# A change to a kernel

A Trainium2 kernel in raw Bass. Each change is traced through the code before it is run; then its result is given, and at the end why.

## The inputs

From the reference program:

~~~python
kernel_name = 'mk_vit_tower_postln_d4_tok_img768_r4_67d91d'
~~~

The reference program's inputs, by name, type and shape:

~~~text
x: float32 [32, 3, 84, 84]
L0_tok_a1_n1g: float32 [147]
L0_tok_a1_n1b: float32 [147]
L0_tok_a1_kqvw: float32 [147, 192]
L0_tok_a1_kqvb: float32 [192]
L0_tok_a1_projw: float32 [64, 64]
L0_tok_a1_projb: float32 [64]
L0_tok_a1_n2g: float32 [64]
L0_tok_a1_n2b: float32 [64]
L0_tok_a1_w1: float32 [64, 64]
L0_tok_a1_b1: float32 [64]
L0_tok_a1_w2: float32 [64, 64]
L0_tok_a1_b2: float32 [64]
L0_tok_a1_w: float32 [32, 64]
L0_tok_a2_n1g: float32 [576]
L0_tok_a2_n1b: float32 [576]
L0_tok_a2_kqvw: float32 [576, 192]
L0_tok_a2_kqvb: float32 [192]
L0_tok_a2_projw: float32 [64, 64]
L0_tok_a2_projb: float32 [64]
L0_tok_a2_n2g: float32 [64]
L0_tok_a2_n2b: float32 [64]
L0_tok_a2_w1: float32 [64, 64]
L0_tok_a2_b1: float32 [64]
L0_tok_a2_w2: float32 [64, 64]
L0_tok_a2_b2: float32 [64]
L0_tok_a2_w: float32 [32, 64]
L0_tok_proj_w: float32 [576, 192]
L0_tok_proj_b: float32 [192]
L0_attn_qkv_w: float32 [576, 192]
L0_attn_proj_w: float32 [192, 192]
L0_attn_proj_b: float32 [192]
L0_attn_rpe_w: float32 [16, 8]
L0_ffn_ln1_w: float32 [192]
L0_ffn_ln2_w: float32 [192]
L0_ffn_c_attn_w: float32 [576, 192]
L0_ffn_c_proj_w: float32 [192, 192]
L0_ffn_w_g: float32 [8, 192]
L0_ffn_c_fc: float32 [8, 192, 768]
L0_ffn_c_proj_e: float32 [8, 768, 192]
L1_attn_w_qkv: float32 [576, 192]
L1_attn_w_proj: float32 [192, 192]
L1_attn_b_proj: float32 [192]
L1_ffn_ln1_g: float32 [192]
L1_ffn_ln1_b: float32 [192]
L1_ffn_in_w: float32 [576, 192]
L1_ffn_in_b: float32 [576]
L1_ffn_out_w: float32 [192, 192]
L1_ffn_out_b: float32 [192]
L1_ffn_mlp_w1: float32 [192, 768]
L1_ffn_mlp_b1: float32 [768]
L1_ffn_mlp_w2: float32 [768, 192]
L1_ffn_mlp_b2: float32 [192]
L1_ffn_ln2_g: float32 [192]
L1_ffn_ln2_b: float32 [192]
L1_ffn_gate_w: float32 [4, 192]
L1_ffn_gate_b: float32 [4]
L1_ffn_exp_w1: float32 [4, 192, 768]
L1_ffn_exp_b1: float32 [4, 768]
L1_ffn_exp_w2: float32 [4, 768, 192]
L1_ffn_exp_b2: float32 [4, 192]
L2_attn_Wq: float32 [192, 768]
L2_attn_Wk: float32 [192, 768]
L2_attn_Wv: float32 [192, 384]
L2_attn_Wg: float32 [192, 384]
L2_attn_Wo: float32 [384, 192]
L2_attn_gn_weight: float32 [384]
L2_attn_gn_bias: float32 [384]
L2_ffn_w_fc: float32 [192, 6144]
L2_ffn_w_proj: float32 [6144, 192]
L2_ffn_w_gate: float32 [192, 8]
L3_attn_w_in: float32 [576, 192]
L3_attn_w_out: float32 [192, 192]
L3_ffn_phi: float32 [64, 16, 192]
L3_ffn_ln_g: float32 [64, 192]
L3_ffn_ln_b: float32 [64, 192]
L3_ffn_w1: float32 [64, 192, 384]
L3_ffn_b1: float32 [64, 384]
L3_ffn_w2: float32 [64, 384, 192]
L3_ffn_b2: float32 [64, 192]
~~~

## The kernel

This version passes the check below. Parts that the changes do not touch are left out, as marked.

~~~python
from contextlib import ExitStack
import numpy as np
import concourse.bass as bass
from concourse import mybir
F32 = mybir.dt.float32
BF16 = mybir.dt.bfloat16
U32 = mybir.dt.uint32
ACT = mybir.ActivationFunctionType
ALU = mybir.AluOpType
AX = mybir.AxisListType.X
ABSMAX = bass.bass_isa.ReduceOp.absmax
IMAGES, TOK, FEAT = 32, 36, 192
GI = 3
GROUPS = -(-IMAGES // GI)
GT = GI * TOK
ALL = GROUPS * GT
F0, F1 = 128, FEAT - 128
HEADS, HD = 12, 16
CH, HPC = 4, 3
CF = HPC * HD
RH, RQK, RV = 6, 128, 64
EPS = 1e-5
SPANS = [(0, 4), (4, 4), (8, 3)]
NEG = -1e30
class Stage:
    def __init__(self, k, name):
        self.k, self.nc, self.name = k, k.nc, f"{name}_{k.count}"
        k.count += 1
        self.sems, self.ctx, self.n_banks = [], ExitStack(), 0
    def __enter__(self):
        return self
    def sb(self, name, shape, dt=F32):
        return self.ctx.enter_context(self.nc.sbuf_tensor(f"{self.name}_{name}", shape, dt))
    def banks(self, n, dt=F32):
        self.n_banks += n
        return [self.ctx.enter_context(self.nc.psum_tensor(f"{self.name}_bank{self.n_banks - n + i}", [128, 2048 // (4 if dt == F32 else 2)], dt))
                for i in range(n)]
    def sem(self, name):
        s = self.nc.alloc_semaphore(f"{self.name}_{name}")
        self.sems.append(s)
        return s
    def block(self):
        return self.nc.Block()
    def __exit__(self, *e):
        if e[0] is None:
            self.nc.clear_and_free_semaphores(self.sems)
            self.nc.all_engine_barrier()
        self.ctx.close()
class Kernel:
    def __init__(self, nc, t, ctx):
        self.nc, self.t, self.count = nc, t, 0
        def sb(name, shape):
            return ctx.enter_context(nc.sbuf_tensor(name, shape, F32))
        self.h = sb("h", [128, GROUPS, FEAT])
        self.r = sb("r", [128, GROUPS, FEAT])
        self.hT0 = sb("hT0", [128, ALL])
        self.hT1 = sb("hT1", [64, ALL])
        self.ident = sb("ident", [128, 128])
        self.ones = sb("ones", [1, 128])
        self.eps = sb("eps", [128, 1])
        self.coef = sb("coef", [128, GROUPS, 8])
# ... lines 62 to 66 left out
                def _(pool):
                    pool.memset(self.ident[:], 0.0).then_inc(cleared, 1)
                    pool.memset(self.ones[:], 1.0)
                    pool.memset(self.eps[:], EPS)
                    pool.memset(self.h[:], 0.0)
                    pool.memset(self.r[:], 0.0)
                    pool.wait_ge(cleared, 1)
                    pool.affine_select(out=self.ident[:], in_=self.ident[:], compare_op=ALU.not_equal, fill=1.0,
                                       base=0, pattern=[[-1, 128]], channel_multiplier=1)
# ... lines 76 to 94 left out
            def _(sp):
                if params:
                    sp.wait_ge(cleared, 2)
                for v, col in params:
                    rows = v.rearrange("(p o) -> p o", o=1)
                    sp.dma_start(affine[0:F0, col:col + 1], rows[0:F0]).then_inc(affine_in, 16)
                    sp.dma_start(affine[0:F1, col + 2:col + 3], rows[F0:FEAT]).then_inc(affine_in, 16)
# ... lines 102 to 130 left out
            def _(act):
                if normalise:
                    act.wait_ge(mv_ready, GROUPS)
                    act.activation(std[0:GT, :], mv[0:GT, :, 1], ACT.Sqrt, bias=k.eps[0:GT, :]).then_inc(std_ready, 1)
                act.wait_ge(cleared, 2)
                if params:
                    act.wait_ge(affine_in, 32 * len(params))
                for s, (g0, n) in enumerate(spans):
                    act.wait_ge(turned, s + 1)
                    act.activation(k.hT0[:, g0 * GT:(g0 + n) * GT], bank0[s][:, 0:n * GT], ACT.Identity,
                                   scale=affine[:, 0:1], bias=affine[:, 1:2])
            @block.tensor
            def _(pe):
                for s, (g0, n) in enumerate(spans):
                    for g in range(g0, g0 + n):
                        at = slice((g - g0) * GT, (g - g0 + 1) * GT)
                        if normalise:
                            pe.wait_ge(z_ready, g + 1)
                        pe.transpose(bank0[s][:, at], dst[0:GT, g, 0:F0], k.ident[0:GT, 0:GT])
                        last = pe.transpose(bank1[s][0:F1, at], dst[0:GT, g, F0:FEAT], k.ident[0:GT, 0:GT])
                    last.then_inc(turned, 1)
def attention_stage(k, name, scale, w_qkv, w_proj, resid, out, b_qkv=None, b_proj=None, causal=False, rpe=None):
    KEYS = HEADS * TOK
    NB = rpe[1] if rpe else 0
    QC, QH = 2, HEADS // 2
    QF = QH * HD
    with Stage(k, name) as st:
# ... lines 158 to 176 left out
        B = st.banks(8)
# ... lines 178 to 408 left out
def load_stage(k, src):
    with Stage(k, "load") as st:
        done = st.sem("done")
        with st.block() as block:
            @block.sync
            def _(sp):
                for g in range(GROUPS):
                    n = min(GT, IMAGES * TOK - g * GT)
                    sp.dma_start(k.h[0:n, g, :], src[g * GT:g * GT + n, :]).then_inc(done, 16)
                sp.wait_ge(done, 16 * GROUPS)
# ... lines 419 to 425 left out
            def _(sp):
                whole = IMAGES * TOK // GT
                sp.dma_start(flat[0:whole * GT, :].rearrange("(g p) f -> p g f", p=GT), src[0:GT, 0:whole, :]).then_inc(stored, 16)
                rest = IMAGES * TOK - whole * GT
                sp.dma_start(flat[whole * GT:, :], src[0:rest, whole, :]).then_inc(stored, 16)
                sp.wait_ge(stored, 32)
def buckets():
    side = int(TOK ** 0.5)
    alpha, beta, gamma = 1.9, 3.8, 15.2
    at = np.stack(np.meshgrid(np.arange(side), np.arange(side), indexing="ij"), -1).reshape(-1, 2).astype(np.float64)
    dis = np.round(np.sqrt(((at[:, None, :] - at[None, :, :]) ** 2).sum(-1)))
    far = np.minimum(np.round(alpha + np.log(np.maximum(dis, 1e-9) / alpha) / np.log(gamma / alpha) * (beta - alpha)), beta).astype(np.int64)
    b = np.where(dis <= alpha, np.round(dis).astype(np.int64), far)
    return b - b.min()
def shape_constants():
# ... lines 441 to 443 left out
    c["causal_mask"] = np.tile(np.where(np.tril(np.ones((TOK, TOK))) > 0, 0.0, NEG), (GI, 1))
    b = buckets()
    nb = int(b.max()) + 1
    c["rpe_onehot"] = np.tile((b[:, None, :] == np.arange(nb)[None, :, None]), (GI, 1, 1))
    c["expert_number"] = np.tile(np.arange(8), (GT, 1))
# ... lines 449 to 459 left out
    c["rotary"] = np.tile(np.stack(tables, 1), (GI, 1, 1, 1))
# ... lines 461 to 468 left out
def gate_stage(k, name, coef, w_gate, b_gate=None, capacity=None):
    E, LANES, BEST = w_gate.shape[1], 8, 2
# ... lines 471 to 484 left out
        before = st.sb("before", [GT, GROUPS, LANES])
# ... lines 486 to 495 left out
            def _(sp):
                sp.dma_start(w0[:], w_gate[0:F0, :]).then_inc(loaded, 16)
                sp.dma_start(w1[:], w_gate[F0:FEAT, :]).then_inc(loaded, 16)
                sp.dma_start(number[:], k.t["expert_number"]).then_inc(loaded, 16)
                if b_gate is not None:
                    sp.dma_start(row[:], b_gate.rearrange("(o n) -> o n", o=1)).then_inc(loaded, 16)
                if capacity is not None:
                    sp.dma_start(earlier[:], k.t["earlier"]).then_inc(loaded, 16)
# ... lines 504 to 521 left out
            def _(act):
                act.wait_ge(step, 2)
                act.activation(odds[:], gap[:], ACT.Exp).then_inc(odds_ready, 1)
# ... lines 525 to 570 left out
def experts_stage(k, name, acc, w1, b1, w2, b2, func, coef=None, start=None):
    E, HID = w1.shape[0], w1.shape[2]
    FT = HID // 128
    TILES = FT * len(SPANS)
    HB, OB = 4, 4
    PAR = 2 if E > 1 else 1
    with Stage(k, name) as st:
# ... lines 578 to 585 left out
        HC, OC, AC = HB, 2 * GROUPS, GROUPS
        n_w = 3 + (b2 is not None)
        def turns(eng, body):
            if E == 1:
                body(0, 0, 0)
            else:
                with eng.Fori(0, E // PAR) as turn:
                    for par in range(PAR):
                        body(turn * PAR + par, par, turn)
        with st.block() as block:
            @block.sync
            def _(sp):
                if b1 is not None:
                    sp.dma_start(b1s[:], b1).then_inc(b1_in, 16)
                def load(e, par, turn):
                    sp.wait_ge(out_made, GROUPS * (e + 1))
                    for dst, src in ((w1a[:, par:par + 1, :], w1[bass.ds(e, 1), 0:F0, :].rearrange("e p n -> p e n")),
                                     (w1b[:, par:par + 1, :], w1[bass.ds(e, 1), F0:FEAT, :].rearrange("e p n -> p e n")),
                                     (w2s[:, par, :, :], w2[bass.ds(e, 1), :, :].rearrange("e (f p) n -> p (e f) n", p=128))):
                        sp.dma_start(dst, src).then_inc(weights_in[par], 16)
                    if b2 is not None:
                        sp.dma_start(b2s[:, par, :], b2[bass.ds(e, 1), :]).then_inc(weights_in[par], 16)
                turns(sp, load)
# ... lines 609 to 611 left out
                def hidden(e, par, s):
                    g0, cnt = SPANS[s]
                    for f in range(FT):
                        n = s * FT + f
                        pe.wait_ge(hid_taken, e * TILES + n + 1)
                        o, at = hbank[(par * TILES + n) % HB][:, 0:cnt * GT], slice(g0 * GT, (g0 + cnt) * GT)
                        pe.matmul(o, w1a[:, par, f * 128:(f + 1) * 128], k.hT0[:, at], start=True, stop=False)
                        pe.matmul(o, w1b[:, par, f * 128:(f + 1) * 128], k.hT1[:, at], start=False, stop=True).then_inc(hid_made, 1)
# ... lines 620 to 632 left out
                def expert(e, par, turn):
                    pe.wait_ge(weights_in[par], (turn + 1) * 16 * n_w)
                    hidden(e, par, 0)
                    hidden(e, par, 1)
                    output(e, par, 0)
                    hidden(e, par, 2)
                    output(e, par, 1)
                    output(e, par, 2)
# ... lines 641 to 648 left out
                def expert(e, par, turn):
                    act.wait_ge(out_made, GROUPS * (e + 1))
                    for s, (g0, cnt) in enumerate(SPANS):
                        for f in range(FT):
                            n = s * FT + f
                            act.wait_ge(hid_made, e * TILES + n + 1)
                            act.sem_inc(passed, 1)
                            bias = b1s[:, bass.ds(e, 1), f:f + 1].rearrange("p a b -> p (a b)")
                            act.activation(hid[:, par, f, g0 * GT:(g0 + cnt) * GT], hbank[(par * TILES + n) % HB][:, 0:cnt * GT],
                                           func, bias=bias).then_inc(hid_taken, 1)
# ... lines 659 to 668 left out
                def expert(e, par, turn):
                    for g in range(GROUPS):
                        dve.wait_ge(out_made, e * GROUPS + g + 1 + OC)
                        dve.wait_ge(added, e * GROUPS + g + 1)
                        o, a = obank[g % OB][0:GT, 0:FEAT], acc[0:GT, g, :]
                        if coef is None:
                            dve.tensor_tensor(a, o, a, ALU.add).then_inc(added, 1)
                        else:
                            dve.scalar_tensor_tensor(a, o, coef[0:GT, g, bass.ds(e, 1)], a, ALU.mult, ALU.add).then_inc(added, 1)
                turns(dve, expert)
def retention_stage(k, name, w_q, w_k, w_v, w_g, w_o, gn_w, gn_b, resid, out):
    HH = RH // 2
    QW, VW = HH * RQK, RH * RV
    CT = VW // 128
    with Stage(k, name) as st:
# ... lines 684 to 695 left out
        O = st.sb("O", [GT, GROUPS, VW])
# ... lines 697 to 700 left out
        OT = st.sb("OT", [128, 2, CT, GT])
        B = st.banks(8)
# ... lines 703 to 908 left out
def quantized_attention_stage(k, name, w_qkv, w_proj, x, out):
    QMAX, MAGIC, LEAST = 127.0, 1.5 * 2.0 ** 23, 1e-8
    WI, WO, X, Q, KK, V, S, PR, C, Y, N = range(11)
    SLOTS = 16
    KEYS = HEADS * TOK
    REAL = IMAGES * TOK
    REST = REAL - (GROUPS - 1) * GT
# ... lines 916 to 918 left out
    with Stage(k, name) as st:
# ... lines 920 to 939 left out
        B = st.banks(8)
# ... lines 941 to 955 left out
        PAIRS = IMAGES // 2
        with st.block() as block:
            @block.sync
            def _(sp):
                sp.dma_start(w0[:], w_qkv[0:F0, :]).then_inc(weights_in, 16)
                sp.dma_start(w1[:], w_qkv[F0:FEAT, :]).then_inc(weights_in, 16)
                sp.dma_start(wp[:], w_proj.rearrange("(c p) n -> p c n", p=CF)).then_inc(weights_in, 16)
                sp.dma_start(hm[:], k.t["head_mask"]).then_inc(masks_in, 16)
                sp.dma_start(vmask[:], k.t["value_mask"]).then_inc(masks_in, 16)
            @block.gpsimd
            def _(pool):
                def reduce(q):
                    pool.wait_ge(local_ready, q + 1)
                    pool.partition_all_reduce(top[:, q:q + 1], peaks[:, q:q + 1], 128, ABSMAX).then_inc(top_ready, 1)
# ... lines 970 to 1062 left out
                def link(ins):
                    steps[0] += 1
                    ins.then_inc(chain, 1)
                    dve.wait_ge(chain, steps[0])
                def local(q):
                    dve.drain().then_inc(chain, 1)
                    steps[0] += 1
                    dve.wait_ge(chain, steps[0])
                    dve.tensor_reduce(low[:, q:q + 1], lows[:, q, :], AX, ALU.min)
                    link(dve.tensor_reduce(peaks[:, q:q + 1], parts[:, q, :], AX, ALU.max))
                    dve.scalar_tensor_tensor(peaks[:, q:q + 1], low[:, q:q + 1], -1.0, peaks[:, q:q + 1], ALU.mult, ALU.max).then_inc(local_ready, 1)
                def extremes(rows, q, slot, src, axes):
                    dve.tensor_reduce(parts[0:rows, q, slot:slot + 1], src, axes, ALU.max)
                    dve.tensor_reduce(lows[0:rows, q, slot:slot + 1], src, axes, ALU.min)
                def scales(q, units):
                    dve.wait_ge(top_ready, q + 1)
                    u = unit[:, q:q + 1]
                    if len(units) == 1:
                        link(dve.tensor_copy(u, scale[:, units[0]:units[0] + 1]))
                    elif len(units) == 2:
                        link(dve.tensor_tensor(u, scale[:, units[0]:units[0] + 1], scale[:, units[1]:units[1] + 1], ALU.mult))
                    link(dve.tensor_tensor(real[:, q:q + 1], top[:, q:q + 1], u, ALU.mult))
                    link(dve.tensor_scalar(scale[:, q:q + 1], real[:, q:q + 1], LEAST, 1.0 / QMAX, ALU.max, ALU.mult))
                    link(dve.reciprocal(back[:, q:q + 1], scale[:, q:q + 1]))
                    link(dve.tensor_tensor(inv[:, q:q + 1], back[:, q:q + 1], u, ALU.mult))
                def rounding(dst, src, q, p):
                    return dve.tensor_scalar(dst, src, inv[0:p, q:q + 1], MAGIC, ALU.mult, ALU.add)
# ... lines 1090 to 1270 left out
def soft_experts_stage(k, name, phi_t, ln_g_t, ln_b_t, w1, b1, w2, b2, h, out):
    NE, D, HID = w1.shape
    SP = phi_t.shape[1] // NE
    SLOTS = NE * SP
    ET = 128 // SP
    TILES = NE // ET
    FT = HID // 128
    ROWS = IMAGES * SP
    RT, RB = ROWS // 128, 128 // SP
    REAL = IMAGES * TOK
    YB = -(-GROUPS // 2)
    MB = 3
    WB = 3
    PAIRS = IMAGES // 2
# ... lines 1285 to 1287 left out
    with Stage(k, name) as st:
# ... lines 1289 to 1296 left out
        CT = st.sb("CT", [128, TILES, REAL])
        DT = out[:].rearrange("p g f -> p (g f)")[:, 0:REAL]
# ... lines 1299 to 1308 left out
        C = Ys[:].rearrange("p i f -> p (i f)")[0:GT, 0:4 * SLOTS].rearrange("p (g s) -> p g s", s=SLOTS)
        CTm = st.sb("CTm", [128, MB * GI * GT + GT])
        Y = h[0:GT]
        B = st.banks(8)
# ... lines 1313 to 1334 left out
                def load(n):
                    wb = n % WB
                    if n >= WB:
                        sp.wait_ge(out_made, RT * (n - WB + 3))
                    for dst, src in ((w1a[:, wb, :], w1[n, 0:F0, :]), (w1b[:, wb, :], w1[n, F0:FEAT, :]),
                                     (w2s[:, wb, :, :], w2[n].rearrange("(f p) n -> p f n", p=128)),
                                     (b2s[:, wb, :], b2[n:n + 1, :].broadcast_to([128, D]))):
                        sp.dma_start(dst, src).then_inc(w_in[wb], 16)
# ... lines 1343 to 1361 left out
                def rstd_of(t):
                    for p in range(PAIRS):
                        pool.wait_ge(x_var, PAIRS * t + p + 1)
                        pool.tensor_scalar(rstd[:, 2 * p:2 * p + 2], mv[:, 2 * p:2 * p + 2, 1], EPS, None, ALU.add).then_inc(x_eps, 1)
                        pool.wait_ge(x_eps, PAIRS * t + p + 1)
                        pool.tensor_tensor(rstd[:, 2 * p:2 * p + 2], rstd[:, 2 * p:2 * p + 2], half[:].broadcast_to([128, 2]), ALU.pow).then_inc(x_rstd, 1)
# ... lines 1368 to 1405 left out
                def logits(t, s):
                    slots, (g0, cnt) = slice(t * 128, (t + 1) * 128), SPANS[s]
                    w, at = width(g0, cnt), slice(g0 * GT, g0 * GT + width(g0, cnt))
                    if s:
                        pe.wait_ge(d_shifted, 3 * t + s)
                    pe.matmul(B[3][:, 0:w], phi0[:, slots], k.hT0[:, at], start=True, stop=False)
                    pe.matmul(B[3][:, 0:w], phi1[:, slots], k.hT1[:, at], start=False, stop=True).then_inc(lt_made, 1)
                def turn_weights(t, s):
                    g0, cnt = SPANS[s]
                    pe.wait_ge(d_ready, 3 * t + s + 1)
                    pe.wait_ge(d_shifted, 3 * (t + 1))
                    if s:
                        pe.wait_ge(dt_ready, 3 * t + s)
                    for g in range(g0, g0 + cnt):
                        m = rows_of(g)
                        last = pe.transpose(B[3][0:m, (g - g0) * 128:(g - g0 + 1) * 128], DT[:, g * GT:g * GT + m], k.ident[:])
                    last.then_inc(d_turned, 1)
# ... lines 1423 to 1450 left out
                def first(t, e):
                    n, wb = t * ET + e, (t * ET + e) % WB
                    pe.wait_ge(w_in[wb], 16 * 4 * (n // WB + 1))
                    pe.wait_ge(scaled, 2 * n + 2)
                    for f in range(FT):
                        fs = slice(f * 128, (f + 1) * 128)
                        pe.wait_ge(hid_taken, FT * n + f + 1)
                        pe.matmul(B[f][:, 0:ROWS], w1a[:, wb, fs], XT0[:, e, :], start=True, stop=False)
                        pe.matmul(B[f][:, 0:ROWS], w1b[:, wb, fs], XT1[:, e, :], start=False, stop=True).then_inc(hid_made, 1)
                def second(t, e):
                    n, par = t * ET + e, e % 2
                    pe.wait_ge(hid_taken, FT * n + FT + FT)
                    for r in range(RT):
                        pe.wait_ge(ys_taken, RT * n + r + 1)
                        o = B[4 + r][:, 0:FEAT]
                        for f in range(FT):
                            last = pe.matmul(o, hid[:, par, f, r * 128:(r + 1) * 128], w2s[:, n % WB, f, :], start=(f == 0), stop=(f == FT - 1))
                        last.then_inc(out_made, 1)
# ... lines 1469 to 1509 left out
            def _(act):
                act.sem_inc(hid_taken, FT)
                act.wait_ge(phi_sum, 2)
                for n, f in enumerate((F0, F1)):
                    act.activation(norm[0:f, n, 1], norm[0:f, n, 0], ACT.Sqrt, bias=tiny[0:f]).then_inc(phi_std, 1)
                for s in range(GROUPS + 2):
                    if s < GROUPS:
                        act.wait_ge(c_peak, s + 1)
                        if s >= 4:
                            act.wait_ge(c_turned, s - 3)
                        for hf in range(2):
                            act.activation(C[:, s % 4, hf * 512:(hf + 1) * 512], B[2 * (s % 2) + hf][0:GT, 0:512], ACT.Exp, bias=cneg[:, s, :],
                                           accum_out=csum[:, s, hf:hf + 1]).then_inc(c_exped, 1)
                    g = s - 2
                    if 0 <= g < GROUPS:
                        act.wait_ge(c_turned, g + 1)
                        m = rows_of(g)
                        for q in range(2):
                            last = act.activation(CT[:, 4 * q:4 * q + 4, g * GT:g * GT + m],
                                                  B[4 + 2 * (g % 2) + q][:, 0:4 * GT].rearrange("p (a t) -> p a t", t=GT)[:, :, 0:m], ACT.Copy)
                        last.then_inc(ct_ready, 1)
                def exponentials(t, s):
                    g0, cnt = SPANS[s]
                    at = slice(g0 * GT, g0 * GT + width(g0, cnt))
                    act.wait_ge(d_shifted, 3 * t + s + 1)
                    act.activation(DT[:, at], DT[:, at], ACT.Exp).then_inc(d_exped, 1)
                def weights(t, s):
                    if t and s == 0:
                        act.wait_ge(x_made, PAIRS * t)
                    g0, cnt = SPANS[s]
                    act.wait_ge(d_turned, 3 * t + s + 1)
                    whole = cnt if rows_of(g0 + cnt - 1) == GT else cnt - 1
                    last = act.activation(Dt[:, g0:g0 + whole, :].rearrange("p g s -> p (g s)"), B[3][0:GT, 0:whole * 128], ACT.Copy)
                    if whole < cnt:
                        m = rows_of(g0 + whole)
                        last = act.activation(Dt[0:m, g0 + whole, :], B[3][0:m, whole * 128:cnt * 128], ACT.Copy)
                    last.then_inc(dt_ready, 1)
                def front(t):
                    for q in range(PAIRS // 2):
                        act.wait_ge(z_turned, PAIRS * t + 2 * q + 2)
                        for XT, bank, f in ((XT0, B[4 + q % 2], F0), (XT1, B[6 + q % 2], F1)):
                            r, b0 = 4 * q // RB, 4 * q % RB
                            for b in range(4):
                                last = act.activation(XT[:].rearrange("d e (r p b) -> d e r p b", r=RT, b=RB)[:, :, r, :, b0 + b],
                                                      bank[0:f, b * 128:(b + 1) * 128].rearrange("d (e p) -> d e p", p=SP), ACT.Copy)
                        last.then_inc(xt_ready, 1)
                def experts(t):
                    for e in range(ET):
                        n, par = t * ET + e, e % 2
                        act.wait_ge(out_made, RT * (n + 1))
                        for f in range(FT):
                            act.wait_ge(hid_made, FT * n + f + 1 + 2 * FT)
                            act.activation(hid[:, par, f, :], B[f][:, 0:ROWS], ACT.Gelu, bias=b1s[:, n, f:f + 1]).then_inc(hid_taken, 1)
                        if t + 1 < TILES and 1 <= e < 4:
                            exponentials(t + 1, e - 1)
                        if t + 1 < TILES and e >= 5:
                            weights(t + 1, e - 5)
                for s in range(3):
                    exponentials(0, s)
                for s in range(3):
                    weights(0, s)
                front(0)
                for t in range(TILES):
                    experts(t)
                    if t + 1 < TILES:
                        front(t + 1)
            @block.vector
            def _(dve):
                steps = [0]
                def link(ins):
                    steps[0] += 1
                    ins.then_inc(chain, 1)
                    dve.wait_ge(chain, steps[0])
                dve.sem_inc(ys_taken, RT)
                dve.memset(tiny[:], 1e-6)
                dve.wait_ge(phi_in, 32)
                by_slot = lambda a: a.rearrange("p (n s) -> p s n", s=SP)
                for n, (f, phi, square) in enumerate(((F0, phi0, XT0), (F1, phi1, XT1))):
                    sq = square[:].rearrange("p e r -> p (e r)")[:, 0:SLOTS]
                    link(dve.tensor_tensor(sq, phi[:], phi[:], ALU.mult))
                    dve.tensor_reduce(norm[0:f, n, 0], by_slot(sq), AX, ALU.add).then_inc(phi_sum, 1)
                for n, (f, phi) in enumerate(((F0, phi0), (F1, phi1))):
                    dve.wait_ge(phi_std, n + 1)
                    link(dve.reciprocal(norm[0:f, n, 0], norm[0:f, n, 1]))
                    p3 = phi[:].rearrange("p (n s) -> p n s", s=SP)
                    dve.tensor_tensor(p3, p3, norm[0:f, n, 0, None].broadcast_to([f, NE, SP]), ALU.mult).then_inc(phi_ready, 1)
                for s in range(GROUPS + 1):
                    if s < GROUPS:
                        for hf in range(2):
                            dve.wait_ge(c_made, 2 * s + hf + 1)
                            last = dve.tensor_reduce(cmax[:, s, hf:hf + 1], B[2 * (s % 2) + hf][0:GT, 0:512], AX, ALU.max)
                        link(last)
                        link(dve.tensor_tensor(cneg[:, s, :], cmax[:, s, 0:1], cmax[:, s, 1:2], ALU.max))
                        dve.tensor_scalar(cneg[:, s, :], cneg[:, s, :], -1.0, None, ALU.mult).then_inc(c_peak, 1)
                    g = s - 1
                    if 0 <= g < GROUPS:
                        dve.wait_ge(c_exped, 2 * g + 2)
                        link(dve.tensor_tensor(call[:, g, :], csum[:, g, 0:1], csum[:, g, 1:2], ALU.add))
                        link(dve.reciprocal(cinv[:, g, :], call[:, g, :]))
                        dve.tensor_scalar(C[:, g % 4, :], C[:, g % 4, :], cinv[:, g, :], None, ALU.mult).then_inc(c_ready, 1)
                image = lambda a, n: a.rearrange("p (i t) -> p i t", t=TOK)
                def shift(t, s):
                    g0, cnt = SPANS[s]
                    w = width(g0, cnt)
                    at, im, n = slice(g0 * GT, g0 * GT + w), slice(g0 * GI, g0 * GI + w // TOK), w // TOK
                    if t and s == 0:
                        dve.wait_ge(d_turned, 3 * t)
                    dve.wait_ge(lt_made, 3 * t + s + 1)
                    link(dve.tensor_reduce(dmax[:, im], image(B[3][:, 0:w], n), AX, ALU.max))
                    dve.tensor_tensor(image(DT[:, at], n), image(B[3][:, 0:w], n), dmax[:, im, None].broadcast_to([128, n, TOK]),
                                      ALU.subtract).then_inc(d_shifted, 1)
                def share(t, s):
                    g0, cnt = SPANS[s]
                    w = width(g0, cnt)
                    at, im, n = slice(g0 * GT, g0 * GT + w), slice(g0 * GI, g0 * GI + w // TOK), w // TOK
                    dve.wait_ge(d_exped, 3 * t + s + 1)
                    link(dve.tensor_reduce(dsum[:, im], image(DT[:, at], n), AX, ALU.add))
                    link(dve.reciprocal(dinv[:, im], dsum[:, im]))
                    dve.tensor_tensor(image(DT[:, at], n), image(DT[:, at], n), dinv[:, im, None].broadcast_to([128, n, TOK]), ALU.mult).then_inc(d_ready, 1)
                def front(t):
                    for s in range(PAIRS + 2):
                        if s < PAIRS:
                            dve.wait_ge(x_made, PAIRS * t + s + 1)
                            for i in range(2):
                                last = dve.bn_stats(stats[:, (2 * s + i) % 8, :], B[s % 4][:, i * FEAT:(i + 1) * FEAT])
                            last.then_inc(x_stats, 1)
                            dve.wait_ge(x_stats, PAIRS * t + s + 1)
                            for i in range(2):
                                last = dve.bn_aggr(mv[:, 2 * s + i, :], stats[:, (2 * s + i) % 8, :])
                            last.then_inc(x_var, 1)
                        p = s - 2
                        if 0 <= p < PAIRS:
                            dve.wait_ge(x_rstd, PAIRS * t + p + 1)
                            if PAIRS * t + p >= 4:
                                dve.wait_ge(z_turned, PAIRS * t + p - 3)
                            for i in range(2):
                                last = dve.tensor_scalar(z[:, p % 4, i, :], B[p % 4][:, i * FEAT:(i + 1) * FEAT], mv[:, 2 * p + i, 0:1],
                                                         rstd[:, 2 * p + i:2 * p + i + 1], ALU.subtract, ALU.mult)
                            last.then_inc(z_ready, 1)
                def prepare(t, e):
                    n = t * ET + e
                    dve.wait_ge(xt_ready, PAIRS // 2 * (t + 1))
                    for XT, ln in ((XT0, lnp0), (XT1, lnp1)):
                        dve.tensor_scalar(XT[:, e, :], XT[:, e, :], ln[:, 0, n:n + 1], ln[:, 1, n:n + 1], ALU.mult, ALU.add).then_inc(scaled, 1)
                def outputs(t, e):
                    n, par = t * ET + e, e % 2
                    dve.wait_ge(w_in[n % WB], 16 * 4 * (n // WB + 1))
                    dve.wait_ge(ys_moved[par], 16 * RT * (ET // 2 * t + e // 2 + 1))
                    for r in range(RT):
                        dve.wait_ge(out_made, RT * n + r + 1 + 2 * RT)
                        dve.tensor_tensor(ys[:, par, r, :], B[4 + r][:, 0:FEAT], b2s[:, n % WB, :], ALU.add).then_inc(ys_taken, 1)
                dve.wait_ge(params_in, 96)
                for s in range(3):
                    shift(0, s)
                for s in range(3):
                    share(0, s)
                front(0)
                for t in range(TILES):
                    if t == TILES - 1:
                        dve.wait_ge(d_turned, 3 * TILES)
                        for g in range(GROUPS):
                            dve.tensor_reduce(out[0:GT, g, :], xm[:, g].rearrange("p j f -> p f j"), AX, ALU.add).then_inc(h_back, 1)
                    prepare(t, 0)
                    prepare(t, 1)
                    for e in range(ET):
                        if e + 2 < ET:
                            prepare(t, e + 2)
                        outputs(t, e)
                        if t + 1 < TILES and e < 3:
                            shift(t + 1, e)
                        if t + 1 < TILES and 2 <= e < 5:
                            share(t + 1, e - 2)
                    if t + 1 < TILES:
                        front(t + 1)
                    for q in range(YB):
                        n = min(2, GROUPS - 2 * q)
                        y, bank = Y[:, 2 * q:2 * q + n, :], B[q][0:GT, 0:n * FEAT].rearrange("p (g f) -> p g f", f=FEAT)
                        dve.wait_ge(y_made, GROUPS * t + 2 * q + n)
                        if t == 0:
                            dve.wait_ge(xm_ready, GI)
                            dve.tensor_copy(y, bank).then_inc(y_added, 1)
                        else:
                            dve.wait_ge(y_added, YB * (t - 1) + q + 1)
                            dve.tensor_tensor(y, y, bank, ALU.add).then_inc(y_added, 1)
                dve.wait_ge(y_added, YB * TILES)
                dve.wait_ge(h_back, GROUPS)
                dve.tensor_tensor(out[0:GT], out[0:GT], Y, ALU.add)
PATCH1 = dict(kernel=7, stride=4, pad=2, side=21)
PATCH2 = dict(kernel=3, stride=2, pad=1, side=11)
SIDE3 = 6
EMB, MRF = 64, 32
def performer_stage(k, name, p, source, features, kp, taps, tiles, images, side, out_map, from_input):
    L = side * side
    TP = images * L // tiles
    TURNS = IMAGES // images
    NC = 2 * MRF + 3 * EMB
    IM = images * MRF
    PB = 4
    SP = [(a, min(PB, tiles - a)) for a in range(0, tiles, PB)]
    NS = len(SP)
    EARLY, RATE = 1, 2
    sums_late = not from_input
    with Stage(k, name) as st:
        wz = st.sb("wz", [kp, taps, 3 * EMB])
        wg, wc = k.r[0:kp, 0:taps, :], k.h[0:kp, 0:taps, :]
        bwide = k.hT0[0:kp, 0:taps * TP].rearrange("p (a n) -> p a n", a=taps)
        wx = st.sb("wx", [kp, taps, NC])
        gz, bz, valid = (st.sb(n, [kp, taps]) for n in ("gz", "bz", "valid"))
        minus = st.sb("minus", [kp, taps])
        avg = st.sb("avg", [kp, kp])
        wt = st.sb("wt", [EMB, MRF])
        kqvb = st.sb("kqvb", [1, 3 * EMB])
        bias = st.sb("bias", [TP, NC])
        projx = st.sb("projx", [EMB + 1, EMB + 1])
        projb = st.sb("projb", [TP, EMB])
        n2 = st.sb("n2", [EMB, 4])
        w1, w2 = st.sb("w1", [EMB, EMB]), st.sb("w2", [EMB, EMB])
        mask = st.sb("mask", [TP, tiles, images])
        half, lnm = st.sb("half", [128, 1]), st.sb("lnm", [128, 1])
        if from_input:
            raw_in = st.sb("raw_in", [kp, images, side, side + 1])
        P, Psq = st.sb("P", [kp, taps, images * L]), st.sb("Psq", [kp, taps, images * L])
        turned = Psq[0:EMB].rearrange("p a n -> p (a n)")[:, 0:(2 * taps + 2) * 128].rearrange("p (t n) -> p t n", n=128)
        sums = st.sb("sums", [kp, 2, images * L])
        kx = st.sb("kx", [TP, tiles, NC + 1])
        mean2, var, rstd = (st.sb(n, [TP, tiles]) for n in ("mean2", "var", "rstd"))
        sq, xd = st.sb("sq", [TP, tiles, 2 * EMB]), st.sb("xd", [TP, tiles, 2])
        E = st.sb("E", [TP, tiles, 2, MRF])
        kp2, qp2 = st.sb("kp2", [TP, tiles, images, MRF]), st.sb("qp2", [TP, tiles, images, MRF])
        vb = st.sb("vb", [TP, tiles, EMB])
        kvT, kvP = st.sb("kvT", [EMB + 1, IM]), st.sb("kvP", [IM, EMB + 1])
        qT = st.sb("qT", [IM, images * L])
        den = st.sb("den", [TP, tiles])
        y1, z = st.sb("y1", [TP, tiles, EMB]), st.sb("z", [TP, tiles, EMB])
        stats, mv, rstd2 = st.sb("stats", [TP, tiles, 6]), st.sb("mv", [TP, tiles, 2]), st.sb("rstd2", [TP, tiles])
        zT, gT = st.sb("zT", [EMB, images * L]), st.sb("gT", [EMB, images * L])
        B = st.banks(8)
        sem = lambda *names: [st.sem(n) for n in names]
        params_in, gain_ready, wide_ready, col_made, wc_ready, w_turned, w_taken, wx_made, wx_ready = sem(
            "params_in", "gain_ready", "wide_ready", "col_made", "wc_ready", "w_turned", "w_taken", "wx_made", "wx_ready")
        bias_made, bias_ready, bt_ready = sem("bias_made", "bias_ready", "bt_ready")
        x_in, p_ready, psq_ready, stats_made, raw_made, var_ready, eps_added, rstd_ready, affine_done = sem(
            "x_in", "p_ready", "psq_ready", "stats_made", "raw_made", "var_ready", "eps_added", "rstd_ready", "affine_done")
        sums_ready, arg_ready, exped, spread, kv_made, kv_ready, kvp_made, kvp_ready, q_turned, q_ready, y_made = sem(
            "sums_ready", "arg_ready", "exped", "spread", "kv_made", "kv_ready", "kvp_made", "kvp_ready", "q_turned", "q_ready", "y_made")
        y_used, y_ready, var2_ready, eps2_added, rstd2_ready, z_ready, z_turned, zt_ready, h_made, g_ready, out_made, out_taken, chain = sem(
            "y_used", "y_ready", "var2_ready", "eps2_added", "rstd2_ready", "z_ready", "z_turned", "zt_ready", "h_made", "g_ready", "out_made", "out_taken", "chain")
        passed, shifted, blank = sem("passed", "shifted", "blank")
        N_PARAMS = 16 * 15
        span = lambda s: slice(SP[s][0] * TP, (SP[s][0] + SP[s][1]) * TP)
        def turns(eng, body):
            with eng.Fori(0, TURNS - 1) as i:
                body(i, False)
            body(TURNS - 1, True)
        with st.block() as block:
            @block.sync
            def _(sp):
                row = lambda a: a.rearrange("(o n) -> o n", o=1)
                sp.wait_ge(wide_ready, 1)
                for dst, src in ((wz, p["kqvw"]), (gz, p["n1g"]), (bz, p["n1b"]), (valid, p["valid"]), (wt, p["w"]), (kqvb, row(p["kqvb"])),
                                 (w1, p["w1"]), (w2, p["w2"]), (mask, p["mask"])):
                    sp.dma_start(dst[:], src).then_inc(params_in, 16)
                sp.dma_start(projx[0:EMB, 0:EMB], p["projw"]).then_inc(params_in, 16)
                sp.dma_start(projb[:], row(p["projb"]).broadcast_to([TP, EMB])).then_inc(params_in, 16)
                for n, v in enumerate(("n2g", "n2b", "b1", "b2")):
                    sp.dma_start(n2[:, n:n + 1], p[v].rearrange("(p o) -> p o", o=1)).then_inc(params_in, 16)
                def shift(i):
                    sp.wait_ge(out_taken, NS * (i + 2))
                    images_of = lambda half: out_map[half * EMB:(half + 1) * EMB, bass.ds(i * images, images)].rearrange("p i y x -> p (i y x)")
                    size = images * (side + 2) ** 2
                    sp.dma_start(images_of(1)[:, 0:size - 1], images_of(0)[:, 1:size]).then_inc(shifted, 16)
                if from_input:
                    def load(i):
                        for a in range(2):
                            sp.dma_start(raw_in[a * (kp // 2):(a + 1) * (kp // 2)].rearrange("p i y x -> p i (y x)"),
                                         source[:, bass.ds(i * images, images), a * (side + 1):(a + side) * (side + 1)]).then_inc(x_in, 16)
                    load(0)
                    sp.wait_ge(p_ready, taps)
                    load(1)
                    with sp.Fori(0, TURNS - 2) as i:
                        sp.wait_ge(p_ready, taps * (i + 2))
                        load(i + 2)
                        shift(i)
                    for i in (TURNS - 2, TURNS - 1):
                        shift(i)
                else:
                    with sp.Fori(0, TURNS) as i:
                        shift(i)
                sp.wait_ge(shifted, 16 * TURNS)
            @block.gpsimd
            def _(pool):
                pool.memset(half[:], -0.5)
                pool.memset(kx[:, :, NC:NC + 1], 1.0)
                pool.memset(avg[:], 1.0 / features)
                pool.memset(projx[:], 0.0).then_inc(eps_added, 1)
                pool.wait_ge(eps_added, 1)
                pool.memset(projx[EMB:EMB + 1, EMB:EMB + 1], 1.0).then_inc(wide_ready, 1)
                def unfold(i):
                    if from_input:
                        pool.wait_ge(x_in, 32 * (i + 1))
                        pool.sem_inc(passed, 1)
                        for a in range(taps):
                            pool.tensor_copy(P[:, a, :].rearrange("p (y x) -> p y x", x=side),
                                             raw_in[:, :, :, a:a + side].rearrange("p i y x -> p (i y) x")).then_inc(p_ready, 1)
                    else:
                        for a in range(taps):
                            y, x, parts = a // 2, a % 2 * 2, EMB if a % 2 else 2 * EMB
                            src = source[0:parts, bass.ds(i * images, images), y:y + 2 * side - 1:2, x:x + 2 * side - 1:2]
                            pool.tensor_copy(P[0:parts, a, :].rearrange("p (i y x) -> p i y x", y=side, x=side), src).then_inc(p_ready, 1)
                def rstd_of(j):
                    pool.wait_ge(var_ready, j + 1)
                    pool.sem_inc(passed, 1)
                    pool.tensor_scalar(rstd[:], var[:], EPS, None, ALU.add).then_inc(eps_added, 1)
                    pool.wait_ge(eps_added, j + 2)
                    pool.tensor_tensor(rstd[:], rstd[:], half[0:TP, :].broadcast_to([TP, tiles]), ALU.pow).then_inc(rstd_ready, 1)
                pool.wait_ge(params_in, N_PARAMS)
                if not from_input:
                    pool.wait_ge(blank, taps // 2)
                unfold(0)
                rstd_of(0)
                def turn(i, last):
                    if not last:
                        pool.wait_ge(raw_made, tiles * (i + 1))
                        pool.wait_ge(psq_ready, i + 1)
                        pool.wait_ge(sums_ready, i + 1)
                        unfold(i + 1)
                    pool.wait_ge(var2_ready, i + 1)
                    pool.sem_inc(passed, 1)
                    pool.tensor_scalar(rstd2[:], mv[:, :, 1], EPS, None, ALU.add).then_inc(eps2_added, 1)
                    pool.wait_ge(eps2_added, i + 1)
                    pool.tensor_tensor(rstd2[:], rstd2[:], half[0:TP, :].broadcast_to([TP, tiles]), ALU.pow).then_inc(rstd2_ready, 1)
                    if not last:
                        rstd_of(i + 1)
                turns(pool, turn)
            @block.tensor
            def _(pe):
                pe.sem_inc(out_made, NS)
                pe.wait_ge(params_in, N_PARAMS)
                pe.wait_ge(gain_ready, taps)
                for a in range(taps):
                    last = pe.matmul(B[0][0:kp, 0:3 * EMB], avg[:, 0:kp], wg[:, a, :], start=(a == 0), stop=(a == taps - 1))
                last.then_inc(col_made, 1)
                pe.wait_ge(gain_ready, taps + 1)
                for a in range(taps):
                    pe.matmul(B[1][0:TP, 0:3 * EMB], bwide[:, a, :], wz[:, a, :], start=(a == 0), stop=False)
                pe.matmul(B[1][0:TP, 0:3 * EMB], k.ones[:, 0:TP], kqvb[:], start=False, stop=True).then_inc(bias_made, 1)
                pe.wait_ge(wc_ready, taps)
                pe.wait_ge(bias_ready, 1)
                for n in range(2 * taps + 2):
                    if n >= 2:
                        pe.wait_ge(w_taken, n - 1)
                    a, c = n // 2, n % 2
                    src, m = (wc[:, a, c * EMB:(c + 1) * EMB], kp) if a < taps else (bias[:, 2 * MRF + c * EMB:2 * MRF + (c + 1) * EMB], TP)
                    pe.transpose(B[2 + n % 2][0:EMB, 0:m], src, k.ident[0:m, 0:m]).then_inc(w_turned, 1)
                for n in range(2 * taps + 2):
                    pe.wait_ge(w_taken, n + 1)
                    if n >= 2:
                        pe.wait_ge(wx_ready, n - 1)
                    m = kp if n < 2 * taps else TP
                    pe.matmul(B[4 + n % 2][0:m, 0:MRF], turned[:, n, 0:m], wt[:], start=True, stop=True).then_inc(wx_made, 1)
                pe.wait_ge(wx_ready, 2 * taps + 3)
                def statistic(m):
                    last = pe.matmul(B[4][0:TP, m:m + 1], sums[:, m % 2, m // 2 * TP:(m // 2 + 1) * TP], avg[:, 0:1], start=True, stop=True)
                    if m == 2 * tiles - 1:
                        last.then_inc(stats_made, 1)
                def project(j, first=False):
                    pe.wait_ge(p_ready, taps * (j + 1))
                    if not first:
                        pe.wait_ge(affine_done, tiles * j)
                        pe.wait_ge(kvp_ready, j)
                    done = 0
                    for n in range(tiles):
                        at = slice(n * TP, (n + 1) * TP)
                        if n == EARLY and not sums_late:
                            pe.wait_ge(sums_ready, j + 1)
                        for a in range(taps):
                            while not sums_late and n >= EARLY and done < min(2 * tiles, RATE * ((n - EARLY) * taps + a)):
                                statistic(done)
                                done += 1
                            last = pe.matmul(B[n // 2][0:TP, n % 2 * NC:(n % 2 + 1) * NC], P[:, a, at], wx[:, a, :], start=(a == 0), stop=(a == taps - 1))
                        if n % 2 or n == tiles - 1:
                            last.then_inc(raw_made, 1 + n % 2)
                    if sums_late:
                        pe.wait_ge(sums_ready, j + 1)
                        for m in range(2 * tiles):
                            statistic(m)
                project(0, True)
                def turn(i, last):
                    pe.wait_ge(spread, 2 * (i + 1))
                    for n in range(tiles):
                        fin = pe.matmul(B[4][0:EMB + 1, 64:64 + IM], kx[:, n, NC - EMB:NC + 1], kp2[:, n].rearrange("p i m -> p (i m)"),
                                        start=(n == 0), stop=(n == tiles - 1))
                    fin.then_inc(kv_made, 1)
                    pe.wait_ge(out_taken, NS * (i + 1))
                    pe.sem_inc(passed, 1)
                    for s, (t0, cnt) in enumerate(SP):
                        for n in range(t0, t0 + cnt):
                            fin = pe.transpose(B[6 + s][0:IM, (n - t0) * TP:(n - t0 + 1) * TP], qp2[:, n].rearrange("p i m -> p (i m)"), k.ident[0:TP, 0:TP])
                        fin.then_inc(q_turned, 1)
                    pe.wait_ge(kv_ready, i + 1)
                    pe.matmul(B[4][0:IM, 256:256 + EMB + 1], kvT[:], projx[:], start=True, stop=True).then_inc(kvp_made, 1)
# ... lines 1911 to 1945 left out
                def square(j, first=False):
                    act.wait_ge(p_ready, taps * (j + 1))
                    if not first:
                        act.wait_ge(sums_ready, j)
                    act.activation(Psq[:], P[:], ACT.Square).then_inc(psq_ready, 1)
                def exponentials(j):
                    act.wait_ge(arg_ready, j + 1)
                    act.activation(E[:], E[:], ACT.Exp, bias=lnm[0:TP, :]).then_inc(exped, 1)
# ... lines 1954 to 1997 left out
            def _(dve):
# ... lines 1999 to 2022 left out
                LINKS = 5
# ... lines 2024 to 2044 left out
                    def link(ins):
                        n[0] += 1
                        ins.then_inc(chain, 1)
                        dve.wait_ge(chain, base + n[0])
# ... lines 2049 to 2071 left out
                SUMS = sums_of(0, 0, True)
                F = SUMS + features_of(0, SUMS)
                PER = F + LINKS
# ... lines 2075 to 2079 left out
                    def link(ins):
                        n[0] += 1
                        ins.then_inc(chain, 1)
                        dve.wait_ge(chain, base + n[0])
# ... lines 2084 to 2110 left out
def unfold_project_stage(k, name, source, w, b, out):
    TAPS = 6
    POOL_TAPS, ACT_TAPS, DVE_TAPS = (0,), (1, 2), (3, 4, 5)
    PARTS = [(0, 6), (6, 6), (12, 6), (18, 6), (24, 6), (30, 2)]
    with Stage(k, name) as st:
        ws = st.sb("w", [2 * EMB, TAPS, FEAT])
        row = st.sb("row", [1, FEAT])
        P = st.sb("P", [2 * EMB, TAPS, ALL])
        B = st.banks(8)
# ... lines 2120 to 2123 left out
            def _(sp):
                sp.dma_start(ws[:], w).then_inc(loaded, 16)
                sp.dma_start(row[:], b.rearrange("(o n) -> o n", o=1)).then_inc(loaded, 16)
            def unfold(copy, i0, cnt, tap):
                y, x, parts = tap // 2, tap % 2 * 2, EMB if tap % 2 else 2 * EMB
                dst = P[0:parts, tap, i0 * TOK:(i0 + cnt) * TOK].rearrange("p (i y x) -> p i y x", y=SIDE3, x=SIDE3)
                return copy(dst, source[0:parts, i0:i0 + cnt, y:y + 2 * SIDE3 - 1:2, x:x + 2 * SIDE3 - 1:2])
            @block.gpsimd
            def _(pool):
                pool.memset(P[:, :, IMAGES * TOK:ALL], 0.0).then_inc(unfolded[0], 1)
                for i0, cnt in PARTS:
                    for tap in POOL_TAPS:
                        unfold(pool.tensor_copy, i0, cnt, tap).then_inc(unfolded[0], 1)
            @block.scalar
            def _(act):
                for i0, cnt in PARTS:
                    for tap in ACT_TAPS:
                        unfold(lambda dst, src: act.activation(dst, src, ACT.Copy), i0, cnt, tap).then_inc(unfolded[1], 1)
# ... lines 2142 to 2157 left out
            def _(dve):
                for tap in range(1, TAPS, 2):
                    dve.memset(P[EMB:2 * EMB, tap, 0:IMAGES * TOK], 0.0).then_inc(blank, 1)
                for i0, cnt in PARTS:
                    for tap in DVE_TAPS:
                        unfold(dve.tensor_copy, i0, cnt, tap).then_inc(unfolded[2], 1)
                for g in range(GROUPS):
                    dve.wait_ge(made, g + 1)
                    dve.tensor_copy(out[0:GT, g, :], B[g % 8][0:GT, 0:FEAT]).then_inc(taken, 1)
# ... lines 2167 to 2170 left out
            def _(pool):
                for m in maps:
                    pool.memset(m[0:EMB, :, 0, :], 0.0)
                    pool.memset(m[0:EMB, :, m.shape[2] - 1, :], 0.0)
            @block.vector
            def _(dve):
                for m in maps:
                    inside = slice(1, m.shape[2] - 1)
                    dve.memset(m[0:EMB, :, inside, 0:1], 0.0)
                    dve.memset(m[0:EMB, :, inside, m.shape[3] - 1:], 0.0)
def tokenizer(k, t, out):
    s1, s2 = PATCH1["side"], PATCH2["side"]
    with ExitStack() as outer:
        map2 = outer.enter_context(k.nc.sbuf_tensor("map2", [2 * EMB, IMAGES, s2 + 2, s2 + 2], F32))
        with ExitStack() as inner:
            map1 = inner.enter_context(k.nc.sbuf_tensor("map1", [2 * EMB, IMAGES, s1 + 2, s1 + 2], F32))
            clear_stage(k, "clear", map1, map2)
            pre = lambda a: {n[3:]: v for n, v in t.items() if n.startswith(a)}
            performer_stage(k, "performer1", pre("a1_"), t["x"], 147, 96, 2, 7, 2, s1, map1, True)
            performer_stage(k, "performer2", pre("a2_"), map1, 576, 2 * EMB, 6, 4, 4, s2, map2, False)
        unfold_project_stage(k, "project", map2, t["tok_w"], t["tok_b"], out)
def tokenizer_inputs(inp):
# ... lines 2193 to 2198 left out
    def spread1(w):
        full = np.zeros((3, 8, 8) + w.shape[1:], f32)
        full[:, :7, :7] = w.reshape((3, 7, 7) + w.shape[1:])
        full = full.reshape((3, 2, 4, 2, 4) + w.shape[1:])
        return np.ascontiguousarray(np.moveaxis(full, (1, 0, 2, 4, 3), (0, 1, 2, 3, 4)).reshape((96, 2) + w.shape[1:]))
    def spread2(w):
        w = w.reshape((64, 3, 3) + w.shape[1:])
        full = np.zeros((2, 64, 3, 2) + w.shape[3:], f32)
        full[0, :, :, 0], full[1, :, :, 0], full[0, :, :, 1] = w[:, :, 0], w[:, :, 1], w[:, :, 2]
        return np.ascontiguousarray(full.reshape((128, 6) + w.shape[3:]))
# ... lines 2209 to 2217 left out
    c["a2_mask"] = np.ascontiguousarray(np.tile(np.eye(4, dtype=f32), (121, 1, 1)))
# ... lines 2219 to 2261 left out
    def by_partition(b):
        return b.reshape(b.shape[0], -1, 128).transpose(2, 0, 1)
# ... lines 2264 to 2281 left out
def kernel(**inputs):
    import concourse.bacc as bacc
    from concourse.bass_utils import run_bass_kernel_spmd
    nc = bacc.Bacc("TRN2", target_bir_lowering=False, num_devices=1)
    constants, buckets_used = shape_constants()
    arrays = {**laid_out(inputs), **constants}
    t = {n: nc.dram_tensor(n, a.shape, mybir.dt.from_np(a.dtype), kind="ExternalInput").ap() for n, a in arrays.items()}
    out = nc.dram_tensor("out", (IMAGES, TOK, FEAT), F32, kind="ExternalOutput").ap()
    tower(nc, t, out, buckets_used)
    result = run_bass_kernel_spmd(nc, [arrays], core_ids=[0])
    return result.results[0]["out"]
~~~

## The check

Each version is built for the chip and then run in the instruction-level simulator with its race detector on. The run must end, and the outputs must be finite and agree with the reference within bounds. A version can fail by a data race, a semaphore race, a deadlock, NaN or inf, wrong values, a read of memory that it has not written, or a refusal by the build. The simulator fills memory that was never written with NaN and refuses most reads of bytes that still belong to an earlier tile.

## Change 1, to the kernel above

~~~diff
--- before.py
+++ after.py
@@ -1707,7 +1707,7 @@
     PB = 4
     SP = [(a, min(PB, tiles - a)) for a in range(0, tiles, PB)]
     NS = len(SP)
-    EARLY, RATE = 1, 2
+    EARLY, RATE = 0, 2
     sums_late = not from_input
     with Stage(k, name) as st:
         wz = st.sb("wz", [kp, taps, 3 * EMB])
~~~

### Trace

1. The diff has one hunk: `EARLY, RATE = 1, 2` becomes `EARLY, RATE = 0, 2`. In the printed lines `EARLY` is read only in `project`, by `if n == EARLY and not sums_late` (wait on `sums_ready`) and by the `while` that paces `statistic`. Touched: PE order around B[0..3] and B[4], buffers `P`, `wx`, `sums`, and semaphores `sums_ready`, `stats_made`, `raw_made`.

2. Which calls are affected? performer1 has from_input=True, so `sums_late = not from_input` is False; tiles=7, taps=2, images=2, side=21, TP=2*441/7=126, NC=64+192=256. performer2 passes False, so `sums_late` is True. Both `not sums_late` tests then fail, and its fourteen-line path runs as before, with its eight statistics after the loop. Only performer1 changes.

3. Statistic counts in performer1, with the limit 14=2*tiles.
Old: the bound is min(14, 2*((n-1)*2+a)), which first reaches 14 at n=4, a=1.
New: the bound is min(14, 2*(2n+a)). At n=0, a=0 it is 0, so none; n=0, a=1 gives m=0,1; n=1, a=0 gives m=2,3; n=2, a=0 gives m=6,7; n=3, a=1 gives m=12,13. `if m == 2 * tiles - 1` fires once, there. For n=4..6 `done` stays 14. All 14 columns are written, and `stats_made` still rises by one per `project`.

4. Does the earlier wait on `sums_ready` form a cycle? The wait moves from before n=1 to before n=0 of the same call. What did PE signal in between? Increments happen under `if n % 2 or n == tiles - 1`; n=0 is neither odd nor 6, so tile 0 signals nothing. In the old order, everything that produces sums for j already had to finish without any signal from `project(j)`. The makers of sums sit in `sums_of`, which is left out, but they see the same PE signals before the wait as before. The pool's `pool.wait_ge(raw_made, tiles * (i + 1))` also could not be met earlier in the old order. No new cycle can arise; this holds for j=0, for a middle j and for the last.

5. Is `sums` read before it is written? The wait `pe.wait_ge(sums_ready, j + 1)` is issued at n=0 before any tap, and the first statistic is at n=0, a=1 behind it on the same queue. So statistics 0 and 1 read finished sums.

6. Does a statistic in B[4] break the open group in B[0]? Tile 0 goes to `B[n // 2]` = B[0], columns 0:256, start at a=0 and stop at a=1; the statistics now fall between them but write B[4]. The Trainium skill's PSUM page says that a `first_mm` matmul clears the written-bits of only the bank holding its output, so B[0]'s partial sum survives. Tiles 0..6 use B[0..3], never B[4]. Each statistic is a complete group (`start=True, stop=True`), so clearing B[4]'s bits does not spoil another statistic's data.

7. Could another engine still be in B[4] when statistic 0 writes? At j=0, setup used `B[4 + n % 2]`; `pe.wait_ge(wx_ready, 2 * taps + 3)` precedes `project(0, True)`. At j≥1 the call opens with `affine_done, tiles * j` and `kvp_ready, j`; the kv columns 64: were handed over by `kv_ready`, awaited before the kvp matmul. Every wait ahead of the first statistic in the old order is still ahead of it, since no wait stood between tile 0 and the first statistic except `sums_ready` itself. The bank's ordering is therefore no weaker.

8. The remaining change is that `stats_made` now comes in the middle of tile 3, when `raw_made` has only gained 2, where it formerly came in tile 4 with 4 gained. Could a reader take `stats_made` as proof that B[0..1] are done? Even in the old order it proved nothing for tiles 4..6, so a reader of raw tiles needs `raw_made` for them; per-bank increments of `1 + n % 2` exist for that. The readers' waits lie in left-out `features_of`/`turn` lines, and cannot be seen. The earlier statistics overwrite nothing of turn j-1, because `affine_done` covers its use of `rstd`.

9. Tile 0's writes to B[0] now come after one more wait, which only strengthens their order. Operands and shapes are unchanged, and no space is added.

10. Forecast: a pass. The riskiest new access is statistic 0 writing B[4] inside tile 0's open group; `pe.wait_ge(sums_ready, j + 1)` at n=0, with `kvp_ready, j` above it, closes it. What remains is an unseen reader that leans on the time of `stats_made`.

Verdict before the run: it passes the check (chance of passing: 91 in 100).

### Result

The version passed the check.

## Why change 1 passed

A near version deadlocked:

~~~text
DeadlockException: Deadlock detected!
simulate(): machine quiescent with 37 timeline(s) still parked — deadlock:
  core 0 I-206: parked on SemWait { wait: SyncWait { sync_type: semaphore, id: 117, ant_name: Some("performer1_2_var_ready"), wait_mode: sem_ge_imm, wait_value: Some(1), wait_reg: None }, receive_overhead_ns: 8 }
  core 0 I-23863: parked on SemWait { wait: SyncWait { sync_type: semaphore, id: 113, ant_name: Some("performer1_2_p_ready"), wait_mode: sem_ge_reg, wait_value: None, wait_reg: Some("SP_tmp_154") }, receive_overhead_ns: 0 }
[cut]
~~~

From that version to this one:

~~~diff
--- before.py
+++ after.py
@@ -1708,5 +1708,5 @@
     SP = [(a, min(PB, tiles - a)) for a in range(0, tiles, PB)]
     NS = len(SP)
-    EARLY, RATE = 1, 1
+    EARLY, RATE = 0, 2
     sums_late = not from_input
     with Stage(k, name) as st:
~~~

The place most easily broken is the pacing of `statistic` in `project`. Only `if m == 2 * tiles - 1` raises `stats_made`, and for performer1 (`tiles` 7, `taps` 2) that is m=13. The `while` runs only inside the tile loop, with no catch-up afterwards unless `sums_late`, so its bound must reach 14 by n=6, a=1.

With `EARLY, RATE = 0, 2` the bound `min(2 * tiles, RATE * ((n - EARLY) * taps + a))` reaches 2*(3*2+1)=14 at n=3, a=1, so every column is issued. `pe.wait_ge(sums_ready, j + 1)` moves to n=0, ahead of the first statistic at a=1. Tile 0 alone raises no `raw_made`, so the earlier wait withholds no signal.

The near version, `1, 1`, peaks at (6-1)*2+1=11: m=11 to 13 are never issued and `stats_made` never rises. Its message shows a wait for `performer1_2_var_ready` to reach 1, which matches `rstd_of(0)`. The `p_ready` wait on `SP_tmp_154` is likely the load loop: Pool, stuck there, never reaches `unfold(1)`. The link from `stats_made` to `var_ready` is in left-out lines.

The deciding rule comes from the code: the pacing must issue all 14 statistics within the loop.

The trace in hindsight. Step 3 decided it: it ran the bound and found m=12 and 13 at n=3, a=1, so `stats_made` still rises once per `project`. The recount agrees, as does the old point n=4, a=1. Steps 4 and 5 rightly close the moved wait.

Step 2 has one false aside: "its fourteen-line path"; the printed body of `project` has 20 lines, of which `sums_late` leaves 17 to run (15 when `first`). Nothing rests on it.

Step 8 leans on left-out lines: the readers of `stats_made` and the affine code behind "`affine_done` covers its use of `rstd`". Step 7 also leaves the readers of B[4] unseen. The pass settles those doubts for the simulated run; the chip was not run.

To carry over. When retuning constants that pace work inside a loop, evaluate the bound at the last trip and check that it reaches the item carrying the only semaphore increment; then check that a wait moved earlier precedes no signal its producers need.
